# A change to a kernel

A Trainium2 kernel in Tile for eight cores. Each change is traced through the code before it is run; then its result is given, and at the end why.

## The inputs

From the reference program:

~~~python
kernel_name = 'mk_adj_preln_d1_adj_r2_b0ef6a'
_drawn_inputs = setup_float32
def setup_float32(seed: int=0):
    np.random.seed(seed)
    _w = jnp.asarray
    def _rec_inputs():
        import jax
        import jax.numpy as jnp
        _gk = jax.random.key(0)
        x = 7.22e-05 + 1 * jax.random.normal(jax.random.fold_in(_gk, 1), (8, 1024, 512), jnp.float32)
        _a = jax.random.bernoulli(jax.random.fold_in(_gk, 2), 0.0078125, (8, 1024, 1024))
        _a = jnp.logical_or(_a, jnp.swapaxes(_a, -1, -2))
        _a = jnp.logical_or(_a, jnp.eye(1024, dtype=bool))
        _af = _a.astype(jnp.float32)
        _af = _af * jax.random.uniform(jax.random.fold_in(_gk, 3), (8, 1024, 1024), jnp.float32, 0.05, 4.42607)
        adj = _af
        return (x, adj)
    x, adj = _rec_inputs()
    def _L0_gnn_setup():
        import jax, jax.numpy as jnp
        import numpy as np
        NUM_HEADS = 16
        key = jax.random.key(0)
        ks = jax.random.split(key, 7)
        B, N, D = (16, 256, 512)
        return {'x': jax.random.normal(ks[0], (B, N, D), dtype=jnp.float32), 'spatial_encoding': jax.random.normal(ks[1], (B, N, N), dtype=jnp.float32), 'edge_encoding': jax.random.normal(ks[2], (B, N, N), dtype=jnp.float32), 'Wq': jax.random.normal(ks[3], (D, D), dtype=jnp.float32) * D ** (-0.5), 'Wk': jax.random.normal(ks[4], (D, D), dtype=jnp.float32) * D ** (-0.5), 'Wv': jax.random.normal(ks[5], (D, D), dtype=jnp.float32) * D ** (-0.5), 'Wo': jax.random.normal(ks[6], (D, D), dtype=jnp.float32) * D ** (-0.5)}
    _L0_gnn_all = _L0_gnn_setup()
    _L0_gnn_in = {k: v for k, v in _L0_gnn_all.items() if k in ('Wq', 'Wk', 'Wv', 'Wo')}
    del _L0_gnn_all
    return {'x': x, 'adj': adj, 'L0_gnn_Wq': _L0_gnn_in['Wq'], 'L0_gnn_Wk': _L0_gnn_in['Wk'], 'L0_gnn_Wv': _L0_gnn_in['Wv'], 'L0_gnn_Wo': _L0_gnn_in['Wo']}
def setup_float32(seed=0):
    import zlib
    import numpy as np
    out = dict(_drawn_inputs(seed))
    spreads = {}
    factors = {'L0_gnn_Wq': 3.005, 'L0_gnn_Wk': 2.957}
    for name, (base, spread) in spreads.items():
        noise = np.random.default_rng([zlib.crc32(name.encode()), seed]).standard_normal(out[name].shape)
        drawn = base * np.exp(spread * noise) if base else spread * noise
        out[name] = jnp.asarray(drawn.astype(out[name].dtype))
    for name, factor in factors.items():
        out[name] = (out[name] * factor).astype(out[name].dtype)
    return out
def setup_inputs():
    return {k: jnp.asarray(v).astype(jnp.bfloat16) for k, v in setup_float32(0).items()}
~~~

## The kernel

This version passes the check below.

~~~python
from collections import deque
import concourse.bass as bass
import concourse.tile as tile
from concourse import mybir
from concourse.masks import make_identity
BF = mybir.dt.bfloat16
F32 = mybir.dt.float32
ALU = mybir.AluOpType
ACTF = mybir.ActivationFunctionType
def input_shard_spec():
    core = ("core_a", "core_b", "hbm")
    return {"x": (core, None, None), "adj": (core, None, None)}
WIDTHS = [256, 256, 256, 128, 128]
def kernel(tc, ins, outs):
    nc = tc.nc
    out = outs[0]
    x = ins["x"][0]
    adj = ins["adj"][0]
    Wq, Wk, Wv, Wo = (ins["L0_gnn_W" + c] for c in "qkvo")
    SCALE = 512.0 ** -0.5
    groups = [list(range(8))]
    starts = [sum(WIDTHS[:i]) for i in range(len(WIDTHS))]
    NCH = len(WIDTHS)
    with (
        tc.sbuf_pool(name="const", bufs=1) as cp,
        tc.sbuf_pool(name="work", bufs=2) as wp,
        tc.sbuf_pool(name="pbuf", bufs=15) as pp,
        tc.psum_pool(name="ring", bufs=3) as ring,
        tc.psum_pool(name="misc", bufs=2) as misc,
    ):
        nc.scalar.preload_act_table_set("natural_log_exp_and_others")
        x_sb = cp.tile([128, 8, 512], BF, name="x_sb")
        w_sb = {n: cp.tile([128, 4, 512], BF, name="w_" + n) for n in "qkvo"}
        adj_sb = cp.tile([128, 8, 1024], BF, name="adj_sb")
        xr = x.rearrange("(b p) d -> p b d", p=128)
        adjr = adj.rearrange("(b p) m -> p b m", p=128)
        wr = {n: w[:, :].rearrange("(b p) k -> p b k", p=128) for n, w in zip("qkvo", (Wq, Wk, Wv, Wo))}
        nc.sync.dma_start(out=x_sb[:, 0:2, :], in_=xr[:, 0:2, :])
        nc.scalar.dma_start(out=w_sb["k"][:, 0, :], in_=wr["k"][:, 0, :])
        nc.sync.dma_start(out=x_sb[:, 2:4, :], in_=xr[:, 2:4, :])
        nc.scalar.dma_start(out=w_sb["q"][:, 0, :], in_=wr["q"][:, 0, :])
        nc.sync.dma_start(out=adj_sb[:, 0:2, :], in_=adjr[:, 0:2, :])
        nc.sync.dma_start(out=x_sb[:, 4:6, :], in_=xr[:, 4:6, :])
        nc.sync.dma_start(out=x_sb[:, 6:8, :], in_=xr[:, 6:8, :])
        for n in "kq":
            nc.sync.dma_start(out=w_sb[n][:, 1:4, :], in_=wr[n][:, 1:4, :])
        nc.sync.dma_start(out=w_sb["v"][:], in_=wr["v"])
        for c in range(1, 4):
            nc.sync.dma_start(out=adj_sb[:, 2 * c:2 * c + 2, :], in_=adjr[:, 2 * c:2 * c + 2, :])
        nc.sync.dma_start(out=w_sb["o"][:], in_=wr["o"])
        ident = cp.tile([128, 128], BF, name="ident")
        make_identity(nc, ident[:])
        epst = cp.tile([128, 1], F32, name="epst")
        nc.vector.memset(epst[:], 1e-5)
        warm = cp.tile([128, 512], BF, name="warm")
        nc.vector.memset(warm[:], 0.0)
        hT = cp.tile([128, 4, 1024], BF, name="hT")
        wT = {n: cp.tile([128, 4, 4, 128], BF, name="wT_" + n) for n in "qk"}
        wvT = cp.tile([128, 4, 512], BF, name="wvT")
        woT = cp.tile([128, 4, 512], BF, name="woT")
        qT = cp.tile([128, 4, 1024], BF, name="qT")
        kT = cp.tile([128, 4, 1024], BF, name="kT")
        v_sb = cp.tile([128, 8, 16, 33], BF, name="v_sb")
        nc.gpsimd.memset(v_sb[:], 1.0)
        wps = ring.tile([128, 512], F32, name="wps", tag="sc")
        for i in range(10):
            nc.tensor.matmul(wps[:], lhsT=warm[:, 0:128], rhs=warm[:], start=True, stop=True)
        def w_transpose(n, dblk, eng):
            ps = misc.tile([128, 4, 128], BF, name="ps", tag="misc")
            for kb in range(4):
                nc.tensor.transpose(ps[:, kb, :], w_sb[n][:, dblk, kb * 128:(kb + 1) * 128], ident[:])
            eng(wT[n][:, dblk], ps[:])
        def wv_transpose(db):
            ps = misc.tile([128, 4, 128], BF, name="ps", tag="misc")
            for kb in range(4):
                nc.tensor.transpose(ps[:, kb, :], w_sb["v"][:, db, kb * 128:(kb + 1) * 128], ident[:])
            nc.vector.tensor_copy(wvT[:, :, db * 128:(db + 1) * 128], ps[:])
        def wo_transpose(jb):
            ps = misc.tile([128, 4, 128], BF, name="ps", tag="misc")
            for db in range(4):
                nc.tensor.transpose(ps[:, db, :], w_sb["o"][:, jb, db * 128:(db + 1) * 128], ident[:])
            nc.vector.tensor_copy(woT[:, :, jb * 128:(jb + 1) * 128], ps[:])
        E = [None] * NCH
        def make_E(c):
            w = WIDTHS[c]
            e = wp.tile([128, 8, w], BF, name="E", tag="E")
            ps = ring.tile([128, 8, w], BF, name="eps", tag="sc")
            for m in range(8):
                for nb in range(w // 128):
                    nc.tensor.transpose(ps[:, m, nb * 128:(nb + 1) * 128],
                                        adj_sb[:, starts[c] // 128 + nb, m * 128:(m + 1) * 128], ident[:])
            nc.scalar.activation(e[:], ps[:], ACTF.Exp, scale=2.0)
            E[c] = e
        def k_proj(g, c0, w, eng):
            ps = misc.tile([128, w], F32, name="ps", tag="misc")
            for kb in range(4):
                nc.tensor.matmul(ps[:], lhsT=wT["k"][:, g, kb, :], rhs=hT[:, kb, c0:c0 + w],
                                 start=kb == 0, stop=kb == 3)
            eng(kT[:, g, c0:c0 + w], ps[:])
        def q_proj(g, c0, w):
            ps = misc.tile([128, w], F32, name="ps", tag="misc")
            for kb in range(4):
                nc.tensor.matmul(ps[:], lhsT=wT["q"][:, g, kb, :], rhs=hT[:, kb, c0:c0 + w],
                                 start=kb == 0, stop=kb == 3)
            nc.vector.tensor_scalar_mul(qT[:, g, c0:c0 + w], ps[:], SCALE)
        def v_proj(m):
            ps = misc.tile([128, 512], F32, name="ps", tag="misc")
            for kb in range(4):
                nc.tensor.matmul(ps[:], lhsT=hT[:, kb, m * 128:(m + 1) * 128], rhs=wvT[:, kb, :],
                                 start=kb == 0, stop=kb == 3)
            nc.vector.tensor_copy(v_sb[:, m, :, 0:32], ps[:].rearrange("p (h d) -> p h d", d=32))
        def ln_pair(bp):
            st = wp.tile([128, 2, 6], F32, name="st")
            mv = wp.tile([128, 2, 2], F32, name="mv")
            for b in range(2):
                nc.vector.bn_stats(st[:, b, :], x_sb[:, 2 * bp + b, :])
            for b in range(2):
                nc.vector.bn_aggr(mv[:, b, :], st[:, b, :])
            lnv = wp.tile([128, 2], F32, name="lnv")
            nc.scalar.activation(lnv[:], mv[:, :, 1], ACTF.Ln, bias=epst[:])
            rstd = wp.tile([128, 2], F32, name="rstd")
            nc.scalar.activation(rstd[:], lnv[:], ACTF.Exp, scale=-0.5)
            ps = misc.tile([128, 4, 256], BF, name="ps", tag="misc")
            for b in range(2):
                hn = wp.tile([128, 512], BF, name="hn")
                nc.vector.tensor_scalar(hn[:], x_sb[:, 2 * bp + b, :], mv[:, b, 0:1], rstd[:, b:b + 1],
                                        op0=ALU.subtract, op1=ALU.mult)
                for kb in range(4):
                    nc.tensor.transpose(ps[:, kb, b * 128:(b + 1) * 128], hn[:, kb * 128:(kb + 1) * 128], ident[:])
            nc.scalar.activation(hT[:, :, bp * 256:(bp + 1) * 256], ps[:], ACTF.Relu)
        oT = [None] * NCH
        class PV:
            def __init__(self, c, g, P):
                self.c, self.g, self.P, self.first = c, g, P, True
                self.nbk = WIDTHS[c] // 128
                self.mpb = 512 // WIDTHS[c]
            def mm(self, hs, ms):
                if self.first:
                    self.acc = misc.tile([128, 4, self.nbk, 33], F32, name="acc", tag="misc")
                for h in hs:
                    for nb in range(self.nbk):
                        for m in ms:
                            nc.tensor.matmul(self.acc[:, h, nb, :],
                                             lhsT=self.P[m // self.mpb][:, h, m % self.mpb, nb * 128:(nb + 1) * 128],
                                             rhs=v_sb[:, m, 4 * self.g + h, :],
                                             start=self.first, stop=m == 7, skip_group_check=True)
                            self.first = False
            def fin(self):
                c, g, acc, nbk = self.c, self.g, self.acc, self.nbk
                rc = wp.tile([128, 4, nbk, 1], F32, name="rc")
                nc.vector.reciprocal(rc[:], acc[:, :, :, 32:33])
                on = wp.tile([128, nbk, 4, 32], BF, name="on")
                nc.vector.tensor_tensor(on[:].rearrange("p nb h d -> p h nb d"), acc[:, :, :, 0:32],
                                        rc[:].broadcast_to([128, 4, nbk, 32]), op=ALU.mult)
                ps = misc.tile([128, nbk, 128], BF, name="ps", tag="misc")
                for nb in range(nbk):
                    nc.tensor.transpose(ps[:, nb, :], on[:, nb].rearrange("p h d -> p (h d)"), ident[:])
                if g == 0:
                    oT[c] = wp.tile([128, 4, nbk, 128], BF, name="oT", tag="oT")
                nc.vector.tensor_copy(oT[c][:, g], ps[:])
        outps = {}
        def out_mm(c, nb, gs):
            if 0 in gs:
                outps[c, nb] = misc.tile([128, 512], F32, name="ops", tag="misc")
            for g in gs:
                nc.tensor.matmul(outps[c, nb][:], lhsT=oT[c][:, g, nb, :], rhs=woT[:, g, :],
                                 start=g == 0, stop=g == 3)
        mine = {}
        def out_fin(c, nb):
            if nb == 0:
                mine[c] = wp.tile([128, WIDTHS[c] // 128, 512], BF, name="mine", tag="mine")
            nc.vector.tensor_tensor(mine[c][:, nb, :], outps[c, nb][:], x_sb[:, starts[c] // 128 + nb, :], op=ALU.add)
        def send(c):
            nbk = WIDTHS[c] // 128
            ev = wp.tile([128, 8, nbk * 512], BF, name="every", tag="every")
            with tc.collective(replica_groups=groups, shared_outs=[ev[:]], sems=1) as cc:
                inc = cc.remote_dma_broadcast_einops(ev[:], mine[c][:].rearrange("p a b -> p (a b)"),
                                                     remote_sem=cc.sems[0], repeat="R p f -> S p R f")
                cc.wait_inc(cc.sems[0], inc, acquire=[ev[:]])
            for nb in range(nbk):
                n0 = starts[c] + nb * 128
                nc.sync.dma_start(out=out[:, n0:n0 + 128, :].rearrange("r p d -> p r d"),
                                  in_=ev[:].rearrange("p r (a d) -> p r a d", a=nbk)[:, :, nb, :])
        bg = deque()
        done = set()
        def add(cost, fn, tag=None):
            bg.append((cost, fn, tag))
        def run_bg(budget):
            while bg and budget > 0:
                cost, fn, tag = bg.popleft()
                fn()
                done.add(tag)
                budget -= cost
            return budget
        def force(tag):
            while tag not in done:
                cost, fn, t = bg.popleft()
                fn()
                done.add(t)
        def add_out(c):
            for nb in range(WIDTHS[c] // 128):
                add(1.0, lambda nb=nb: (out_mm(c, nb, range(4)), out_fin(c, nb)))
            add(0.0, lambda: send(c))
        def add_pv(pv):
            for h in range(4):
                add(0.22 * pv.nbk, lambda h=h: pv.mm([h], range(8)))
            add(0.3, pv.fin)
            if pv.g == 3:
                add_out(pv.c)
        carry = 0.0
        cpy = nc.vector.tensor_copy
        w_transpose("k", 0, nc.scalar.copy)
        w_transpose("q", 0, nc.scalar.copy)
        for g in range(1, 4):
            add(0.3, lambda g=g: w_transpose("k", g, cpy))
            add(0.3, lambda g=g: w_transpose("q", g, cpy))
            add(1.05, lambda g=g: k_proj(g, 0, 512, cpy))
            add(1.05, lambda g=g: k_proj(g, 512, 512, cpy))
            add(0.5, lambda g=g: q_proj(g, 0, WIDTHS[0]), ("q", 0, g))
            if g == 1:
                for db in range(4):
                    add(0.3, lambda db=db: wv_transpose(db))
            for m in range(3 * (g - 1), min(8, 3 * g)):
                add(1.05, lambda m=m: v_proj(m))
        for jb in range(4):
            add(0.3, lambda jb=jb: wo_transpose(jb))
        for c in range(NCH):
            w = WIDTHS[c]
            mpb = 512 // w
            last_c = c == NCH - 1
            for g in range(4):
                last = last_c and g == 3
                if c + g > 0:
                    force(("q", c, g))
                if g == 1 and not last_c:
                    add(1.0, lambda c=c: make_E(c + 1), ("E", c + 1))
                if g == 2 and not last_c:
                    for gg in range(4):
                        add(0.25 * WIDTHS[c + 1] / 128,
                            lambda c=c, gg=gg: q_proj(gg, starts[c + 1], WIDTHS[c + 1]), ("q", c + 1, gg))
                if g == 0 and c > 0:
                    force(("E", c))
                P = []
                pv = PV(c, g, P)
                if last:
                    while bg:
                        run_bg(100)
                    out_mm(c, 0, [0, 1, 2])
                for mp in range(8 // mpb):
                    if c == 0 and g == 0:
                        ln_pair(mp)
                        k_proj(0, mp * 256, 256, nc.vector.tensor_copy)
                        if mp == 0:
                            q_proj(0, 0, WIDTHS[0])
                            make_E(0)
                    ex = pp.tile([128, 4, mpb, w], BF, name="ex", tag="ex")
                    for hp in range(2):
                        sc = ring.tile([128, 2, mpb, w], F32, name="sc", tag="sc")
                        for mi in range(mpb):
                            m = mpb * mp + mi
                            for hh in range(2):
                                h = 2 * hp + hh
                                nc.tensor.matmul(sc[:, hh, mi, :],
                                                 lhsT=kT[32 * h:32 * h + 32, g, m * 128:(m + 1) * 128],
                                                 rhs=qT[32 * h:32 * h + 32, g, starts[c]:starts[c] + w],
                                                 start=True, stop=True, skip_group_check=True)
                        nc.scalar.activation(ex[:, 2 * hp:2 * hp + 2], sc[:], ACTF.Exp)
                        if last:
                            nc.vector.tensor_tensor(
                                ex[:, 2 * hp:2 * hp + 2], ex[:, 2 * hp:2 * hp + 2],
                                E[c][:, mpb * mp:mpb * (mp + 1), :].unsqueeze(1).broadcast_to([128, 2, mpb, w]),
                                op=ALU.mult)
                    if not last:
                        nc.vector.tensor_tensor(
                            ex[:], ex[:],
                            E[c][:, mpb * mp:mpb * (mp + 1), :].unsqueeze(1).broadcast_to([128, 4, mpb, w]),
                            op=ALU.mult)
                    P.append(ex)
                    if last:
                        pv.mm(range(4), range(mp * mpb, (mp + 1) * mpb))
                    elif c + g > 0 or mp == 3:
                        carry = run_bg(carry + 1.3)
                        carry = min(carry, 0.0)
                if not last:
                    add_pv(pv)
        pv.fin()
        out_mm(NCH - 1, 0, [3])
        out_fin(NCH - 1, 0)
        send(NCH - 1)
~~~

## The check

Each version is built for the chip and then run in the instruction-level simulator with its race detector on. The run must end, and the outputs must be finite and agree with the reference within bounds. A version can fail by a data race, a semaphore race, a deadlock, NaN or inf, wrong values, a read of memory that it has not written, or a refusal by the build. The simulator fills memory that was never written with NaN and refuses most reads of bytes that still belong to an earlier tile. Tile gives a tile its slot at its first write; tiles of one tag take their slots in the order in which the code first writes them, while other ready work may be reordered; a deadlock over slots is found when the kernel is built.

## Change 1, to the kernel above

~~~diff
--- before.py
+++ after.py
@@ -11,6 +11,8 @@
     core = ("core_a", "core_b", "hbm")
     return {"x": (core, None, None), "adj": (core, None, None)}
 WIDTHS = [256, 256, 256, 128, 128]
+SUPER = 3
+BUDGET = 1.25
 def kernel(tc, ins, outs):
     nc = tc.nc
     out = outs[0]
@@ -24,7 +26,10 @@
     with (
         tc.sbuf_pool(name="const", bufs=1) as cp,
         tc.sbuf_pool(name="work", bufs=2) as wp,
-        tc.sbuf_pool(name="pbuf", bufs=15) as pp,
+        tc.sbuf_pool(name="lnp", bufs=3) as lp,
+        tc.sbuf_pool(name="ep", bufs=3) as ep,
+        tc.sbuf_pool(name="op", bufs=3) as op_,
+        tc.sbuf_pool(name="pbuf", bufs=14) as pp,
         tc.psum_pool(name="ring", bufs=3) as ring,
         tc.psum_pool(name="misc", bufs=2) as misc,
     ):
@@ -63,27 +68,28 @@
         v_sb = cp.tile([128, 8, 16, 33], BF, name="v_sb")
         nc.gpsimd.memset(v_sb[:], 1.0)
         wps = ring.tile([128, 512], F32, name="wps", tag="sc")
-        for i in range(10):
+        for i in range(14):
             nc.tensor.matmul(wps[:], lhsT=warm[:, 0:128], rhs=warm[:], start=True, stop=True)
-        def w_transpose(n, dblk, eng):
+        vcopy, acopy = nc.vector.tensor_copy, nc.scalar.copy
+        def transposes(ps, src, n):
+            for i in range(n):
+                nc.tensor.transpose(ps[:, i, :], src(i), ident[:])
+        def w_transpose(n, dblk, eng=vcopy):
             ps = misc.tile([128, 4, 128], BF, name="ps", tag="misc")
-            for kb in range(4):
-                nc.tensor.transpose(ps[:, kb, :], w_sb[n][:, dblk, kb * 128:(kb + 1) * 128], ident[:])
+            transposes(ps, lambda kb: w_sb[n][:, dblk, kb * 128:(kb + 1) * 128], 4)
             eng(wT[n][:, dblk], ps[:])
         def wv_transpose(db):
             ps = misc.tile([128, 4, 128], BF, name="ps", tag="misc")
-            for kb in range(4):
-                nc.tensor.transpose(ps[:, kb, :], w_sb["v"][:, db, kb * 128:(kb + 1) * 128], ident[:])
-            nc.vector.tensor_copy(wvT[:, :, db * 128:(db + 1) * 128], ps[:])
+            transposes(ps, lambda kb: w_sb["v"][:, db, kb * 128:(kb + 1) * 128], 4)
+            vcopy(wvT[:, :, db * 128:(db + 1) * 128], ps[:])
         def wo_transpose(jb):
             ps = misc.tile([128, 4, 128], BF, name="ps", tag="misc")
-            for db in range(4):
-                nc.tensor.transpose(ps[:, db, :], w_sb["o"][:, jb, db * 128:(db + 1) * 128], ident[:])
-            nc.vector.tensor_copy(woT[:, :, jb * 128:(jb + 1) * 128], ps[:])
+            transposes(ps, lambda db: w_sb["o"][:, jb, db * 128:(db + 1) * 128], 4)
+            vcopy(woT[:, :, jb * 128:(jb + 1) * 128], ps[:])
         E = [None] * NCH
         def make_E(c):
             w = WIDTHS[c]
-            e = wp.tile([128, 8, w], BF, name="E", tag="E")
+            e = ep.tile([128, 8, w], BF, name="E", tag="E")
             ps = ring.tile([128, 8, w], BF, name="eps", tag="sc")
             for m in range(8):
                 for nb in range(w // 128):
@@ -91,7 +97,7 @@
                                         adj_sb[:, starts[c] // 128 + nb, m * 128:(m + 1) * 128], ident[:])
             nc.scalar.activation(e[:], ps[:], ACTF.Exp, scale=2.0)
             E[c] = e
-        def k_proj(g, c0, w, eng):
+        def k_proj(g, c0, w, eng=vcopy):
             ps = misc.tile([128, w], F32, name="ps", tag="misc")
             for kb in range(4):
                 nc.tensor.matmul(ps[:], lhsT=wT["k"][:, g, kb, :], rhs=hT[:, kb, c0:c0 + w],
@@ -108,26 +114,31 @@
             for kb in range(4):
                 nc.tensor.matmul(ps[:], lhsT=hT[:, kb, m * 128:(m + 1) * 128], rhs=wvT[:, kb, :],
                                  start=kb == 0, stop=kb == 3)
-            nc.vector.tensor_copy(v_sb[:, m, :, 0:32], ps[:].rearrange("p (h d) -> p h d", d=32))
-        def ln_pair(bp):
-            st = wp.tile([128, 2, 6], F32, name="st")
-            mv = wp.tile([128, 2, 2], F32, name="mv")
+            vcopy(v_sb[:, m, :, 0:32], ps[:].rearrange("p (h d) -> p h d", d=32))
+        mv, rstd = {}, {}
+        def ln_stats(bp):
+            st = lp.tile([128, 2, 6], F32, name="st")
+            mv[bp] = lp.tile([128, 2, 2], F32, name="mv")
             for b in range(2):
                 nc.vector.bn_stats(st[:, b, :], x_sb[:, 2 * bp + b, :])
             for b in range(2):
-                nc.vector.bn_aggr(mv[:, b, :], st[:, b, :])
-            lnv = wp.tile([128, 2], F32, name="lnv")
-            nc.scalar.activation(lnv[:], mv[:, :, 1], ACTF.Ln, bias=epst[:])
-            rstd = wp.tile([128, 2], F32, name="rstd")
-            nc.scalar.activation(rstd[:], lnv[:], ACTF.Exp, scale=-0.5)
-            ps = misc.tile([128, 4, 256], BF, name="ps", tag="misc")
+                nc.vector.bn_aggr(mv[bp][:, b, :], st[:, b, :])
+        def ln_rstd(bp):
+            lnv = lp.tile([128, 2], F32, name="lnv")
+            nc.scalar.activation(lnv[:], mv[bp][:, :, 1], ACTF.Ln, bias=epst[:])
+            rstd[bp] = lp.tile([128, 2], F32, name="rstd")
+            nc.scalar.activation(rstd[bp][:], lnv[:], ACTF.Exp, scale=-0.5)
+        hps = {}
+        def ln_apply(bp):
+            hps[bp] = misc.tile([128, 4, 256], BF, name="ps", tag="misc")
             for b in range(2):
-                hn = wp.tile([128, 512], BF, name="hn")
-                nc.vector.tensor_scalar(hn[:], x_sb[:, 2 * bp + b, :], mv[:, b, 0:1], rstd[:, b:b + 1],
+                hn = lp.tile([128, 512], BF, name="hn")
+                nc.vector.tensor_scalar(hn[:], x_sb[:, 2 * bp + b, :], mv[bp][:, b, 0:1], rstd[bp][:, b:b + 1],
                                         op0=ALU.subtract, op1=ALU.mult)
                 for kb in range(4):
-                    nc.tensor.transpose(ps[:, kb, b * 128:(b + 1) * 128], hn[:, kb * 128:(kb + 1) * 128], ident[:])
-            nc.scalar.activation(hT[:, :, bp * 256:(bp + 1) * 256], ps[:], ACTF.Relu)
+                    nc.tensor.transpose(hps[bp][:, kb, b * 128:(b + 1) * 128], hn[:, kb * 128:(kb + 1) * 128], ident[:])
+        def ln_relu(bp):
+            nc.scalar.activation(hT[:, :, bp * 256:(bp + 1) * 256], hps[bp][:], ACTF.Relu)
         oT = [None] * NCH
         class PV:
             def __init__(self, c, g, P):
@@ -145,27 +156,27 @@
                                              rhs=v_sb[:, m, 4 * self.g + h, :],
                                              start=self.first, stop=m == 7, skip_group_check=True)
                             self.first = False
-            def fin(self):
-                c, g, acc, nbk = self.c, self.g, self.acc, self.nbk
+            def norm(self):
+                nbk, acc = self.nbk, self.acc
                 rc = wp.tile([128, 4, nbk, 1], F32, name="rc")
                 nc.vector.reciprocal(rc[:], acc[:, :, :, 32:33])
-                on = wp.tile([128, nbk, 4, 32], BF, name="on")
-                nc.vector.tensor_tensor(on[:].rearrange("p nb h d -> p h nb d"), acc[:, :, :, 0:32],
+                self.on = wp.tile([128, nbk, 4, 32], BF, name="on")
+                nc.vector.tensor_tensor(self.on[:].rearrange("p nb h d -> p h nb d"), acc[:, :, :, 0:32],
                                         rc[:].broadcast_to([128, 4, nbk, 32]), op=ALU.mult)
+            def fin(self):
+                c, g, nbk = self.c, self.g, self.nbk
                 ps = misc.tile([128, nbk, 128], BF, name="ps", tag="misc")
-                for nb in range(nbk):
-                    nc.tensor.transpose(ps[:, nb, :], on[:, nb].rearrange("p h d -> p (h d)"), ident[:])
-                if g == 0:
-                    oT[c] = wp.tile([128, 4, nbk, 128], BF, name="oT", tag="oT")
-                nc.vector.tensor_copy(oT[c][:, g], ps[:])
-        outps = {}
+                transposes(ps, lambda nb: self.on[:, nb].rearrange("p h d -> p (h d)"), nbk)
+                if oT[c] is None:
+                    oT[c] = op_.tile([128, 4, nbk, 128], BF, name="oT", tag="oT")
+                vcopy(oT[c][:, g], ps[:])
+        outps, mine = {}, {}
         def out_mm(c, nb, gs):
             if 0 in gs:
                 outps[c, nb] = misc.tile([128, 512], F32, name="ops", tag="misc")
             for g in gs:
                 nc.tensor.matmul(outps[c, nb][:], lhsT=oT[c][:, g, nb, :], rhs=woT[:, g, :],
                                  start=g == 0, stop=g == 3)
-        mine = {}
         def out_fin(c, nb):
             if nb == 0:
                 mine[c] = wp.tile([128, WIDTHS[c] // 128, 512], BF, name="mine", tag="mine")
@@ -185,105 +196,163 @@
         done = set()
         def add(cost, fn, tag=None):
             bg.append((cost, fn, tag))
-        def run_bg(budget):
-            while bg and budget > 0:
-                cost, fn, tag = bg.popleft()
-                fn()
-                done.add(tag)
-                budget -= cost
-            return budget
+        def pop():
+            cost, fn, tag = bg.popleft()
+            fn()
+            done.add(tag)
+            return cost
         def force(tag):
             while tag not in done:
-                cost, fn, t = bg.popleft()
-                fn()
-                done.add(t)
-        def add_out(c):
-            for nb in range(WIDTHS[c] // 128):
-                add(1.0, lambda nb=nb: (out_mm(c, nb, range(4)), out_fin(c, nb)))
-            add(0.0, lambda: send(c))
+                pop()
         def add_pv(pv):
-            for h in range(4):
-                add(0.22 * pv.nbk, lambda h=h: pv.mm([h], range(8)))
-            add(0.3, pv.fin)
+            add(0.45 * pv.nbk, lambda: pv.mm([0, 1], range(8)))
+            add(0.45 * pv.nbk, lambda: (pv.mm([2, 3], range(8)), pv.norm()))
+            late.append((pv.c, 0.15 * pv.nbk, pv.fin))
             if pv.g == 3:
-                add_out(pv.c)
+                for nb in range(pv.nbk):
+                    late.append((pv.c, 1.05, lambda nb=nb: (out_mm(pv.c, nb, range(4)), out_fin(pv.c, nb))))
+                late.append((pv.c, 0.0, lambda: send(pv.c)))
+        late = deque()
+        def drain_late():
+            while late:
+                _, cost, fn = late.popleft()
+                add(cost, fn)
+        SW = starts[SUPER]
+        add(0.5, lambda: q_proj(0, WIDTHS[0], SW - WIDTHS[0]), ("q", 0))
+        add(1.1, lambda: make_E(1), ("E", 1))
+        for db in range(4):
+            add(0.3, lambda db=db: wv_transpose(db))
+        def add_quad(g):
+            add(0.3, lambda: w_transpose("k", g))
+            add(0.3, lambda: w_transpose("q", g))
+            add(1.05, lambda: k_proj(g, 0, 512))
+            add(1.05, lambda: k_proj(g, 512, 512))
+            add(1.05, lambda: q_proj(g, 0, 512))
+            if SW > 512:
+                add(0.5, lambda: q_proj(g, 512, SW - 512))
+            add(0, lambda: None, ("q", g))
+        for m in range(8):
+            add(1.05, lambda m=m: v_proj(m))
+        for c in range(2, SUPER):
+            add(1.1, lambda c=c: make_E(c), ("E", c))
+        add_quad(1)
+        def finish_mult(item):
+            if item is None:
+                return
+            ex, c, mp, mpb, w = item
+            nc.vector.tensor_tensor(
+                ex[:], ex[:],
+                E[c][:, mpb * mp:mpb * (mp + 1), :].unsqueeze(1).broadcast_to([128, 4, mpb, w]),
+                op=ALU.mult)
+        units = [(c, g) for g in range(4) for c in range(SUPER)]
+        units += [(c, g) for c in range(SUPER, NCH) for g in range(4)]
         carry = 0.0
-        cpy = nc.vector.tensor_copy
-        w_transpose("k", 0, nc.scalar.copy)
-        w_transpose("q", 0, nc.scalar.copy)
-        for g in range(1, 4):
-            add(0.3, lambda g=g: w_transpose("k", g, cpy))
-            add(0.3, lambda g=g: w_transpose("q", g, cpy))
-            add(1.05, lambda g=g: k_proj(g, 0, 512, cpy))
-            add(1.05, lambda g=g: k_proj(g, 512, 512, cpy))
-            add(0.5, lambda g=g: q_proj(g, 0, WIDTHS[0]), ("q", 0, g))
-            if g == 1:
-                for db in range(4):
-                    add(0.3, lambda db=db: wv_transpose(db))
-            for m in range(3 * (g - 1), min(8, 3 * g)):
-                add(1.05, lambda m=m: v_proj(m))
-        for jb in range(4):
-            add(0.3, lambda jb=jb: wo_transpose(jb))
-        for c in range(NCH):
-            w = WIDTHS[c]
-            mpb = 512 // w
-            last_c = c == NCH - 1
-            for g in range(4):
-                last = last_c and g == 3
-                if c + g > 0:
-                    force(("q", c, g))
-                if g == 1 and not last_c:
-                    add(1.0, lambda c=c: make_E(c + 1), ("E", c + 1))
-                if g == 2 and not last_c:
+        pend = None
+        pend_pv = []
+        with tc.manual_schedule(engines={mybir.EngineType.PE, mybir.EngineType.Activation, mybir.EngineType.DVE}):
+            ln_stats(0)
+            ln_rstd(0)
+            w_transpose("k", 0, acopy)
+            w_transpose("q", 0, acopy)
+            ln_stats(1)
+            ln_apply(0)
+            ln_rstd(1)
+            ln_relu(0)
+            make_E(0)
+            ln_stats(2)
+            ln_apply(1)
+            k_proj(0, 0, 256)
+            q_proj(0, 0, WIDTHS[0])
+            ln_rstd(2)
+            ln_relu(1)
+            for u, (c, g) in enumerate(units):
+                w = WIDTHS[c]
+                mpb = 512 // w
+                nsteps = 8 // mpb
+                last = u == len(units) - 1
+                if u > 0:
+                    force(("q", g) if c < SUPER else ("q", c, g))
+                    force(("E", c)) if c > 0 else None
+                if (c, g) == (0, 1):
+                    add_quad(2)
+                if (c, g) == (0, 2):
+                    add_quad(3)
+                if (c, g) == (0, 3):
+                    for jb in range(4):
+                        add(0.3, lambda jb=jb: wo_transpose(jb))
+                nxt = SUPER if (c, g) == (min(1, SUPER - 1), 3) else (c + 1 if c >= SUPER and g == 1 else None)
+                if nxt is not None and nxt < NCH:
+                    add(0.55 * WIDTHS[nxt] / 128, lambda n=nxt: make_E(n), ("E", nxt))
                     for gg in range(4):
-                        add(0.25 * WIDTHS[c + 1] / 128,
-                            lambda c=c, gg=gg: q_proj(gg, starts[c + 1], WIDTHS[c + 1]), ("q", c + 1, gg))
-                if g == 0 and c > 0:
-                    force(("E", c))
+                        add(0.27 * WIDTHS[nxt] / 128,
+                            lambda n=nxt, gg=gg: q_proj(gg, starts[n], WIDTHS[n]), ("q", nxt, gg))
                 P = []
                 pv = PV(c, g, P)
-                if last:
-                    while bg:
-                        run_bg(100)
-                    out_mm(c, 0, [0, 1, 2])
-                for mp in range(8 // mpb):
-                    if c == 0 and g == 0:
-                        ln_pair(mp)
-                        k_proj(0, mp * 256, 256, nc.vector.tensor_copy)
-                        if mp == 0:
-                            q_proj(0, 0, WIDTHS[0])
-                            make_E(0)
+                for mp in range(nsteps):
+                    if u == 0:
+                        if mp < 3:
+                            if mp == 0:
+                                ln_stats(3)
+                        if 1 <= mp:
+                            k_proj(0, mp * 256, 256, vcopy)
+                    if last and mp == 0:
+                        finish_mult(pend)
+                        pend = None
+                        drain_late()
+                        while bg:
+                            pop()
+                        drain_late()
+                        while bg:
+                            pop()
+                        out_mm(c, 0, [0, 1, 2])
                     ex = pp.tile([128, 4, mpb, w], BF, name="ex", tag="ex")
+                    scs = [ring.tile([128, 2, mpb, w], F32, name="sc", tag="sc") for _ in range(2)]
+                    for mi in range(mpb):
+                        m = mpb * mp + mi
+                        for h in range(4):
+                            nc.tensor.matmul(scs[h // 2][:, h % 2, mi, :],
+                                             lhsT=kT[32 * h:32 * h + 32, g, m * 128:(m + 1) * 128],
+                                             rhs=qT[32 * h:32 * h + 32, g, starts[c]:starts[c] + w],
+                                             start=True, stop=True, skip_group_check=True)
                     for hp in range(2):
-                        sc = ring.tile([128, 2, mpb, w], F32, name="sc", tag="sc")
-                        for mi in range(mpb):
-                            m = mpb * mp + mi
-                            for hh in range(2):
-                                h = 2 * hp + hh
-                                nc.tensor.matmul(sc[:, hh, mi, :],
-                                                 lhsT=kT[32 * h:32 * h + 32, g, m * 128:(m + 1) * 128],
-                                                 rhs=qT[32 * h:32 * h + 32, g, starts[c]:starts[c] + w],
-                                                 start=True, stop=True, skip_group_check=True)
-                        nc.scalar.activation(ex[:, 2 * hp:2 * hp + 2], sc[:], ACTF.Exp)
+                        nc.scalar.activation(ex[:, 2 * hp:2 * hp + 2], scs[hp][:], ACTF.Exp)
                         if last:
                             nc.vector.tensor_tensor(
                                 ex[:, 2 * hp:2 * hp + 2], ex[:, 2 * hp:2 * hp + 2],
                                 E[c][:, mpb * mp:mpb * (mp + 1), :].unsqueeze(1).broadcast_to([128, 2, mpb, w]),
                                 op=ALU.mult)
-                    if not last:
-                        nc.vector.tensor_tensor(
-                            ex[:], ex[:],
-                            E[c][:, mpb * mp:mpb * (mp + 1), :].unsqueeze(1).broadcast_to([128, 4, mpb, w]),
-                            op=ALU.mult)
                     P.append(ex)
+                    if u == 0 and mp < 3:
+                        if mp < 2:
+                            ln_apply(mp + 2)
+                            if mp == 0:
+                                ln_rstd(3)
+                            ln_relu(mp + 2)
                     if last:
                         pv.mm(range(4), range(mp * mpb, (mp + 1) * mpb))
-                    elif c + g > 0 or mp == 3:
-                        carry = run_bg(carry + 1.3)
-                        carry = min(carry, 0.0)
+                        continue
+                    if u == 0 and mp < 3:
+                        finish_mult(pend)
+                        pend = (ex, c, mp, mpb, w)
+                        continue
+                    carry = max(carry + BUDGET, 0.0)
+                    first = True
+                    while bg and carry > 0.25:
+                        carry -= pop()
+                        if first:
+                            finish_mult(pend)
+                            pend = None
+                            first = False
+                    finish_mult(pend)
+                    pend = (ex, c, mp, mpb, w)
+                    carry = min(carry, 0.5)
+                    drain_late()
+                    if pend_pv:
+                        add_pv(pend_pv.pop(0))
                 if not last:
-                    add_pv(pv)
-        pv.fin()
-        out_mm(NCH - 1, 0, [3])
-        out_fin(NCH - 1, 0)
-        send(NCH - 1)
+                    pend_pv.append(pv)
+            pv.norm()
+            pv.fin()
+            out_mm(NCH - 1, 0, [3])
+            out_fin(NCH - 1, 0)
+            send(NCH - 1)
~~~

### Trace

1. Hunks in order.
 - Constants `SUPER = 3`, `BUDGET = 1.25`.
 - Pools: `lnp`, `ep`, `op` with three bufs each; `pbuf` 15 to 14. PSUM pools unchanged.
 - Warm-up 10 to 14 matmuls on `wps`; a `transposes` helper; default engines.
 - `ln_pair` split into `ln_stats`, `ln_rstd`, `ln_apply`, `ln_relu`, with dicts `mv`, `rstd`, `hps` (a `misc` tile).
 - `PV.fin` split into `norm` (keeps `self.on`) and `fin`; `oT` from `op_`.
 - Background queue: `pop`, `late`, `drain_late`, new `add_pv` costs, `add_quad`, `finish_mult`, `pend`, `pend_pv`.
 - Main loop over `units`, inside `tc.manual_schedule` for PE, Activation, DVE; scores use two ring tiles at once; the last unit flushes at `mp == 0`.

2. SBUF space, bytes per partition. Const: x 8192, w 16384, adj 16384, ident 256, epst 32, warm 1024, hT 8192, wT 8192, wvT and woT 8192, qT and kT 16384, v_sb 8448: 91680. `ex` 14 x 4096 = 57344, total 149024. E 12288, oT 6144, hn 3072, small LN tiles 480: 171008. `rc` 64, `on` 1024, `mine` 4096, `every` 2 x 16384: 208960. The Trainium skill's SBUF page leaves about 208 KiB, 212992. It fits by about 3,900 bytes.

3. PSUM. `sc` [128,2,mpb,w] F32 is 4096 bytes, two banks, and `eps` at w = 256 is 4096 bytes. Three slots make six banks. `misc` is one bank twice. Eight in all. In `scs[h // 2][:, h % 2, mi, :]` each h owns one bank (mpb*w*4 = 2048 bytes). Do two row tiles write one bank? No: h=0 and h=1 are a bank apart, h=2 and h=3 are in the other tile. The repeated `start=True` at mi=1 clears bits only, and nothing accumulates there. Closed.

4. Prologue order under a fixed per-engine order. `misc` tiles: k transpose, q transpose, hps0, hps1, k_proj, q_proj. hps0 needs the ACT copy of the k tile, which is earlier. k_proj needs `ln_relu(0)`, earlier on ACT. q_proj may need `ln_relu(1)`, written later, but that sits on ACT behind `ln_rstd(2)` and waits only on PE and DVE work already written. No cycle. `mv[3]` reuses the slot of `mv[0]`, whose readers `ln_rstd(0)` and `ln_apply(0)` are earlier.

5. Unit (0,0). mp=0 scores read kT 0:256 and qT 0:256, written by `k_proj(0, 0, 256)` and `q_proj(0, 0, WIDTHS[0])`. mp=1 runs `k_proj(0, 256, 256)` after `ln_relu(1)`; mp=2 after `ln_relu(2)`; mp=3 after `ln_relu(3)`, which mp=1 issued. At mp=3 bg pops `q_proj(0, 256, 512)` and `make_E(1)`: carry 1.25, .75, -.35. hT is complete. Good.

6. Can the 14 `ex` slots deadlock? ex 15 needs the slot of ex 1, so `pv.mm` for (0,0) must come on PE before PE blocks on ring slots.
 - Step 5: three wv transposes, carry 0; pv00 appended behind v_proj, E2 and quad 1.
 - Step 6: wv, v0, carry -.1. Step 7: v1, .1. Step 8: v2, v3, -.75.
 - Unit (2,0): `force(("E", c))` pops v4..v7 and E2.
 - Step 9: one w_transpose, .2. Step 10: w_transpose, k_proj, .1. Step 11: k_proj, q_proj, -.75. Step 12: q_proj, 0.
 - Unit (0,1): force pops the tag item. Step 13: pv00 both halves, -.55. Step 14: fin00, pv10 first half, -.5. Step 15: pv10 second half.
 ex 1..4 are released at step 13, two before the need; ex 5..8 at step 15 for ex 19. pv20 finishes at step 20, needed by ex 23. By step 24 the queue has nearly drained. Later load per 256-wide unit is 2.1 against 5.0 of budget. No deadlock here.

7. Does pv read an unmultiplied ex? pv00 is added at step 5, after `finish_mult(pend)` on ex 4 in that same step. `v_sb` blocks precede it in the FIFO. Closed.

8. `misc` with `acc` held: the two pv halves are adjacent in bg, so `acc` is closed by `norm` before another misc tile. `mm([2, 3])` runs with `first` False onto bits cleared by the first start, and overwrites, as the Trainium skill's PSUM page states. `on` has two slots: fin n is drained one step after pv n is added, and pv n+1 is added at least two steps after, so fin n precedes norm n+1.

9. Tail. `add_pv` is reached only through
 `if pend_pv: add_pv(pend_pv.pop(0))` at the end of a step that does not `continue`. Units at w = 128 have two steps. Unit (4,2): mp=0 adds pv(4,1), mp=1 finds pend_pv empty, and the unit's end runs `pend_pv.append(pv)`, so pend_pv = [pv(4,2)]. The next unit is (4,3), `last`.

10. Is pv(4,2) taken up inside the last unit? At mp=0: `finish_mult(pend)`, `drain_late()`, `while bg: pop()`, twice over. Those touch `late` and `bg`. pv(4,2) is in neither; it is in `pend_pv`, which these lines do not read. Then `out_mm(c, 0, [0, 1, 2])`. At the end of both steps, `if last: pv.mm(...); continue` skips the `add_pv` line. After the loop `pv.norm()` and `pv.fin()` belong to (4,3). So (4,2) never gets `mm`, `norm` or `fin`.

11. Who writes oT[4][:, 2]? Only `vcopy(oT[c][:, g], ps[:])` with g=2, which never runs. `out_mm(4, 0, [0,1,2])` has `lhsT=oT[c][:, g, nb, :]` with g=2 and reads those 256 bytes per partition. oT[4] is the fifth tile of tag `oT` on three slots, so it reuses a slot. Each of oT[0], oT[1] and oT[2] filled its whole 2048 bytes, and oT[3] filled the first 1024. The g=2 range, bytes 512..767, thus holds an earlier tile's data whichever slot it gets. The read is of bytes this tile has not written.

12. Could another fault precede it? `oT[3]` needs `out_mm` of an early chunk, which lies earlier in the FIFO. In the last unit `outps` and `acc` take both `misc` slots; `norm` frees `acc`, `fin` takes that slot, and the output tile closes afterwards. No cycle. Ring: two `sc` plus one `eps` fit in three slots, and their exps stand earlier on ACT.

13. Weighing. Space, PSUM banks, the ex look-ahead and the prologue close. The one certain fault is the deferred pv(4,2), left in `pend_pv` when the last unit flushes. It is met on every schedule, at the third matmul of `out_mm(4, 0, [0, 1, 2])`. The forecast is a refused read of oT[4][:, 2], which still holds an earlier tile's bytes; wrong values would follow only if such a read were let through.

Verdict before the run: it reads memory that it has not written, or goes out of bounds (chance of passing: 3 in 100).

### Result

The version read memory that it had not written, or went out of bounds.

~~~text
concourse.bass_interp.WorkerFailure: Worker process crashed during simulation: 1 (exit code 1), 2 (exit code 1), 4 (exit code 1), 5 (exit code 1), 6 (exit code 1), 7 (exit code 1), 8 (exit code 1)
Worker 1 raised RuntimeError: Attempt to read data for sbuf tensor oT_2758 (id: 159) accessed memory that's potentially conflicting with
- oT_851 (line 171, id: 71)
(The other workers' errors are in this exception's `raised`, and on stderr.)
~~~

## Trying a fix

Steps 10 and 11 found it: the refused tile `oT_2758` is likely `oT[4]`, whose g=2 part `out_mm(c, 0, [0, 1, 2])` reads unwritten while the bytes still belong to `oT_851`. The last flush has to queue the unit left in `pend_pv`.

~~~diff
--- before.py
+++ after.py
@@ -300,4 +300,6 @@
                         pend = None
                         drain_late()
+                        while pend_pv:
+                            add_pv(pend_pv.pop(0))
                         while bg:
                             pop()
~~~

The first `while bg` loop now runs both halves and `norm` of (4,2), and the second `drain_late()` brings its `fin` before `out_mm`. Its last `ex` is already multiplied, and `fin` of (4,1) stays ahead of the new `norm`. Each `misc` tile closes before the output tile opens, and no pool grows. The remaining risk is an end-of-kernel fault that the stopped simulation hid, such as a race or wrong values. Chance of passing: 88 in 100.

The patched version passed the check.

The run confirms the forecast: with pv(4,2) queued in the last flush, the version passes, and no race or wrong value was hidden behind the refused read. It was not run on a chip. The patch cures the fault, since `mm`, `norm` and `fin` of (4,2) now run before `out_mm`. It gives up no part of the change and adds no pool space. The printed code shows no other place to mend.

## Why change 1 failed

The rule is the checker's: it refuses most reads of bytes that still belong to an earlier tile, this matmul's among them. The omission itself comes from the code.

The kernel before change 1 called `add_pv(pv)` as each non-last unit ended, so `while bg` reached every one.

A chip would be harmed: by the code, old data would enter the projection of the last 128 rows (not run).

The trace in hindsight. Steps 9 to 11 decided it, and they hold. One figure is too low: step 6 gives the later load of a 256-wide unit as 2.1. That counts only the pv halves and `fin`. `add_quad(3)` adds 4.25 at unit (0,2), which makes 6.35 against 5.0, and the g=3 units carry 2.1 more for the output projection. Step 6's conclusion stands all the same: the build found no slot deadlock. The recount of SBUF also holds, 208960 bytes with about 3,900 spare. The first result settles that the build accepted the space, since the simulation had begun. The pass of the patched version supports the closures in steps 3 to 8. No step rested on left-out lines, and the trace named no second fault.

To carry over. When work passes through a new deferral list before the main queue, check that the final flush empties every list in order before the first read of the results. Follow the next-to-last unit by hand, above all where the last iteration skips the line that drains the list.
